# A change to a kernel

A Trainium2 kernel in Tile. Each change is traced through the code before it is run; then its result is given, and at the end why.

## The inputs

From the reference program:

~~~python
kernel_name = 'mk_cond_resid_d1_seqx_r2_c37050'
_drawn_inputs = setup_inputs
def setup_inputs(seed: int=0):
    np.random.seed(seed)
    _w = jnp.asarray
    def _rec_inputs():
        import jax
        import jax.numpy as jnp
        _rk = jax.random.key(seed)
        x = 7.22e-05 + 1 * jax.random.normal(jax.random.fold_in(_rk, 1), (8, 512, 1024), jnp.float32)
        _lenS = 512 - jax.random.randint(jax.random.fold_in(_rk, 7), (8,), 0, max(1, 512 // 4) + 1, jnp.int32)
        _lenS2 = 512 - jax.random.randint(jax.random.fold_in(_rk, 8), (8,), 0, max(1, 512 // 4) + 1, jnp.int32)
        cond_2048 = jax.random.bernoulli(jax.random.fold_in(_rk, 11), 0.5063, (8, 1024)).astype(jnp.float32)
        return (x, cond_2048)
    x, cond_2048 = _rec_inputs()
    def _L0_cond_setup():
        import jax, jax.numpy as jnp
        import numpy as np
        NH = 8
        NEG = -1e+30
        key = jax.random.key(seed)
        k1, k2, k3, k4 = jax.random.split(key, 4)
        B, D, T = (4, 512, 1024)
        x = jax.random.normal(k1, (B, D, T), dtype=jnp.float32)
        mask = jax.random.randint(k2, (B, T), 0, 2).astype(jnp.float32)
        lim = float(np.sqrt(6.0 / (D + D)))
        Wq = jax.random.uniform(k3, (D, D), dtype=jnp.float32, minval=-lim, maxval=lim)
        Wo = jax.random.uniform(k4, (D, D), dtype=jnp.float32, minval=-lim, maxval=lim)
        return {'x': x, 'mask': mask, 'Wq': Wq, 'Wo': Wo}
    _L0_cond_all = _L0_cond_setup()
    _L0_cond_in = {k: v for k, v in _L0_cond_all.items() if k in ('Wq', 'Wo')}
    del _L0_cond_all
    return {'x': x, 'cond_2048': cond_2048, 'L0_cond_Wq': _L0_cond_in['Wq'], 'L0_cond_Wo': _L0_cond_in['Wo']}
def setup_inputs(seed=0):
    import zlib
    import numpy as np
    out = dict(_drawn_inputs(seed))
    spreads = {}
    factors = {}
    for name, (base, spread) in spreads.items():
        noise = np.random.default_rng([zlib.crc32(name.encode()), seed]).standard_normal(out[name].shape)
        drawn = base * np.exp(spread * noise) if base else spread * noise
        out[name] = jnp.asarray(drawn.astype(out[name].dtype))
    for name, factor in factors.items():
        out[name] = (out[name] * factor).astype(out[name].dtype)
    return out
~~~

## The kernel

This version passes the check below.

~~~python
import math
from collections import deque
from contextlib import ExitStack
import concourse.bass as bass
import concourse.tile as tile
from concourse import mybir
from concourse.masks import make_identity
from concourse._compat import with_exitstack
F32 = mybir.dt.float32
AF = mybir.ActivationFunctionType
ALU = mybir.AluOpType
PSUM = bass.MemoryType.PSUM
DRAM = bass.MemoryType.DRAM
NH = 8
NEG = -1e30
BIG = 3.0e38
@with_exitstack
def kernel_body(
    ctx: ExitStack,
    tc: tile.TileContext,
    x: bass.AP,
    mask: bass.AP,
    wq: bass.AP,
    wo: bass.AP,
    out: bass.AP,
):
    nc = tc.nc
    B, D, T = x.shape
    P = 128
    DK = D // NH
    SCALE = 1.0 / math.sqrt(DK)
    ND = D // P
    NT = T // P
    NB = 512
    NN = T // NB
    G = NB // P
    const = ctx.enter_context(tc.tile_pool(name="const", bufs=1))
    sb = ctx.enter_context(tc.tile_pool(name="sb", bufs=2))
    ps = ctx.enter_context(tc.tile_pool(name="ps", bufs=2, space=PSUM))
    dr = ctx.enter_context(tc.tile_pool(name="dr", bufs=2, space=DRAM))
    ident = const.tile([P, P], F32, name="ident")
    make_identity(nc, ident)
    wqT = const.tile([P, ND, D], F32, name="wqT")
    woT = const.tile([P, ND, D], F32, name="woT")
    def bank(name):
        return ps.tile([P, NB], F32, tag="t", name=name, bufs=3)
    turns = [0]
    def evict(dst, src):
        turns[0] += 1
        if turns[0] % 2:
            nc.scalar.copy(dst, src)
        else:
            nc.vector.tensor_copy(dst, src)
    xs, cqs, ncs, npens = {}, {}, {}, {}
    def load_batch(b):
        xs[b] = []
        for c in range(ND):
            xt = sb.tile([P, T], F32, tag="x", name=f"x_{b}_{c}", bufs=2 * ND)
            nc.sync.dma_start(xt, x[b, c * P : (c + 1) * P, :])
            xs[b].append(xt)
        cq = sb.tile([P, NT], F32, tag="cq", name=f"cq_{b}")
        with nc.allow_non_contiguous_dma(reason="a column of the mask"):
            nc.sync.dma_start(cq, mask[b].rearrange("(t p) -> p t", p=P))
        n = sb.tile([P, T], F32, tag="nc", name=f"nc_{b}")
        nc.sync.dma_start(n, mask[b].partition_broadcast(P))
        npen = sb.tile([P, T], F32, tag="npen", name=f"npen_{b}")
        nc.gpsimd.tensor_scalar(npen, n, -1.0, NEG, ALU.add, ALU.mult)
        nc.gpsimd.tensor_scalar(n, n, -SCALE, None, ALU.mult)
        cqs[b], ncs[b], npens[b] = cq, n, npen
    def load_weights(w, wT, nm):
        wn = sb.tile([P, ND, D], F32, tag="eT", name=f"{nm}_n")
        nc.sync.dma_start(wn, w.rearrange("(c p) d -> p c d", p=P))
        for dc in range(ND):
            pt = bank(f"{nm}_t{dc}")
            for ec in range(ND):
                nc.tensor.transpose(
                    pt[:, ec * P : (ec + 1) * P], wn[:, ec, dc * P : (dc + 1) * P], ident
                )
            evict(wT[:, dc, :], pt)
    pairs = {}
    def prep_tasks(b, pr):
        qT = sb.tile([P, T], F32, tag="qT", name=f"qT_{b}_{pr}")
        kT = sb.tile([P, T], F32, tag="kT", name=f"kT_{b}_{pr}")
        v = sb.tile([P, NT, P], F32, tag="v", name=f"v_{b}_{pr}", bufs=3)
        pairs[b, pr] = (qT, kT, v)
        pq = {}
        def project(n, dcs):
            cols = slice(n * NB, (n + 1) * NB)
            if dcs[0] == 0:
                pq[n] = bank(f"pq_{b}_{pr}_{n}")
            for dc in dcs:
                nc.tensor.matmul(
                    pq[n],
                    wqT[:, dc, pr * P : (pr + 1) * P],
                    xs[b][dc][:, cols],
                    start=(dc == 0),
                    stop=(dc == ND - 1),
                )
            if dcs[-1] < ND - 1:
                return
            nc.vector.tensor_copy(qT[:, cols], pq.pop(n))
            nc.gpsimd.tensor_tensor(kT[:, cols], qT[:, cols], ncs[b][:, cols], ALU.mult)
        def values(g):
            pv = bank(f"pv_{b}_{pr}_{g}")
            for i in range(G):
                t = g * G + i
                nc.tensor.transpose(pv[:, i * P : (i + 1) * P], qT[:, t * P : (t + 1) * P], ident)
            evict(v[:, g * G : (g + 1) * G, :].rearrange("p a b -> p (a b)"), pv)
        tasks = [
            lambda n=n, h=h: project(n, list(range(h * ND // 2, (h + 1) * ND // 2)))
            for n in range(NN)
            for h in range(2)
        ]
        return tasks + [lambda g=g: values(g) for g in range(NT // G)]
    ss, ls, eTs, sums, avs, rbs, cTs = {}, {}, {}, {}, {}, {}, {}
    def scores(u):
        b, pr, qc = u
        qT, kT, _ = pairs[b, pr]
        nm = "%d_%d_%d" % u
        s = [ps.tile([P, T], F32, tag="s", name=f"s_{nm}_{j}") for j in range(2)]
        for n in range(NN):
            for j in range(2):
                h = slice(j * DK, (j + 1) * DK)
                nc.tensor.matmul(
                    s[j][:, n * NB : (n + 1) * NB],
                    qT[h, qc * P : (qc + 1) * P],
                    kT[h, n * NB : (n + 1) * NB],
                    start=True,
                    stop=True,
                )
        ss[u] = s
        ls[u] = [None, None]
        if qc % G == 0:
            sums[b, pr, qc // G] = sb.tile([P, 2, G], F32, tag="sum", name=f"sum_{nm}", bufs=3)
    def logits(u, j):
        b, pr, qc = u
        nm = "%d_%d_%d_%d" % (*u, j)
        l = sb.tile([P, T], F32, tag="l", name=f"l_{nm}", bufs=4)
        least = sb.tile([P, 1], F32, tag="least", name=f"least_{nm}", bufs=4)
        nc.vector.tensor_tensor_reduce(
            l, ss[u][j], npens[b], cqs[b][:, qc : qc + 1], BIG, ALU.add, ALU.min, least
        )
        ls[u][j] = (l, least)
    def exponents(u, j):
        b, pr, qc = u
        l, least = ls[u][j]
        acc = sums[b, pr, qc // G]
        nc.scalar.activation(
            l, l, AF.Exp, bias=least, scale=-1.0, accum_out=acc[:, j, qc % G : qc % G + 1]
        )
    def turn(u, j, g):
        b, pr, qc = u
        half = (b, pr, qc // G)
        if half not in eTs:
            eTs[half] = sb.tile([P, 2, NT, NB], F32, tag="eT", name="eT_%d_%d_%d" % half)
        e = ls[u][j][0]
        pt = bank("pt_%d_%d_%d_%d_%d" % (*u, j, g))
        for i in range(G):
            k = g * G + i
            nc.tensor.transpose(pt[:, i * P : (i + 1) * P], e[:, k * P : (k + 1) * P], ident)
        q = qc % G
        evict(
            eTs[half][:, j, g * G : (g + 1) * G, q * P : (q + 1) * P],
            pt.rearrange("p (a b) -> p a b", a=G),
        )
    def shares(half):
        b, pr, hf = half
        nm = "%d_%d_%d" % half
        acc = sums.pop(half)
        pt = bank(f"pr_{nm}")
        nc.tensor.transpose(pt[: 2 * G, :P], acc.rearrange("p a b -> p (a b)"), ident)
        ri = sb.tile([2 * G, P], F32, tag="ri", name=f"ri_{nm}")
        nc.vector.reciprocal(ri, pt[: 2 * G, :P])
        row = dr.tile([2, NB], F32, tag="row", name=f"row_{nm}")
        nc.sync.dma_start(row.rearrange("j (g p) -> (j g) p", p=P), ri)
        rb = sb.tile([P, NB], F32, tag="rb", name=f"rb_{nm}")
        for j in range(2):
            nc.sync.dma_start(rb[j * DK : (j + 1) * DK, :], row[j].partition_broadcast(DK))
        rbs[half] = rb
    def attend(half, k):
        b, pr, hf = half
        nm = "%d_%d_%d" % half
        v = pairs[b, pr][2]
        if k == 0:
            avs[half] = ps.tile([P, NB], F32, tag="av", name=f"av_{nm}", bufs=1)
        av = avs[half]
        for j in range(2):
            h = slice(j * DK, (j + 1) * DK)
            nc.tensor.matmul(
                av[h, :], v[:, k, h], eTs[half][:, j, k, :], start=(k == 0), stop=(k == NT - 1)
            )
        if k < NT - 1:
            return
        if hf == 0:
            cTs[b, pr] = sb.tile([P, T], F32, tag="cT", name=f"cT_{b}_{pr}", bufs=ND + 2)
        nc.vector.tensor_tensor(
            cTs[b, pr][:, hf * NB : (hf + 1) * NB], av, rbs.pop(half), ALU.mult
        )
        del avs[half], eTs[half]
        if hf == NN - 1 and pr == ND - 1:
            extra.extend(
                lambda ec=ec, n=n, h=h: output(b, ec, n, h)
                for ec in range(ND)
                for n in range(NN)
                for h in range(2)
            )
    pos = {}
    def output(b, ec, n, h):
        cols = slice(n * NB, (n + 1) * NB)
        if h == 0:
            pos[b, ec, n] = bank(f"po_{b}_{ec}_{n}")
        po = pos[b, ec, n]
        for dc in range(h * ND // 2, (h + 1) * ND // 2):
            nc.tensor.matmul(
                po,
                woT[:, dc, ec * P : (ec + 1) * P],
                cTs[b, dc][:, cols],
                start=(dc == 0),
                stop=(dc == ND - 1),
            )
        if h == 0:
            return
        o = sb.tile([P, NB], F32, tag="o", name=f"o_{b}_{ec}_{n}", bufs=3)
        nc.vector.tensor_tensor(o, po, xs[b][ec][:, cols], ALU.add)
        nc.gpsimd.dma_start(out[b, ec * P : (ec + 1) * P, cols], o)
    extra = deque()
    order = [(b, pr) for b in range(B) for pr in range(ND)]
    units = [(b, pr, qc) for b, pr in order for qc in range(NT)]
    with tc.manual_schedule():
        load_weights(wq, wqT, "wq")
        load_batch(0)
        for task in prep_tasks(*order[0]):
            task()
        load_weights(wo, woT, "wo")
        attending = deque()
        for i in range(len(units) + 2 * G):
            new = units[i] if i < len(units) else None
            old = units[i - 1] if 1 <= i <= len(units) else None
            if new:
                b, pr, qc = new
                if qc == 0:
                    if pr == 2 and b + 1 < B:
                        load_batch(b + 1)
                    nxt = order.index((b, pr)) + 1
                    if nxt < len(order):
                        extra.extend(prep_tasks(*order[nxt]))
                scores(new)
            for t in range(4):
                j, g = divmod(t, 2)
                if old:
                    turn(old, j, g)
                if new and g == 0:
                    logits(new, j)
                if new and g == 1:
                    exponents(new, j)
                if t % 2 == 0 and attending:
                    attend(*attending.popleft())
                if t % 2 == 1 and extra:
                    extra.popleft()()
            if old and old[2] % G == G - 1:
                half = (old[0], old[1], old[2] // G)
                shares(half)
                attending.extend((half, k) for k in range(NT))
            if old:
                del ls[old], ss[old]
        while extra:
            extra.popleft()()
_INS = ['x', 'cond_2048', 'L0_cond_Wq', 'L0_cond_Wo']
_OUTS = [((8, 512, 1024), 'float32')]
def kernel(**inputs):
    import numpy as _np
    import concourse.bacc as _bacc
    import concourse.tile as _tile
    from concourse import mybir as _mybir
    from concourse.bass_utils import run_bass_kernel_spmd as _run
    nc = _bacc.Bacc("TRN2", target_bir_lowering=False, num_devices=1)
    arrays, args = {}, []
    for name in _INS:
        a = _np.ascontiguousarray(inputs[name])
        arrays[f"in_{name}_dram"] = a
        args.append(nc.dram_tensor(f"in_{name}_dram", a.shape, _mybir.dt.from_np(a.dtype), kind="ExternalInput").ap())
    for i, (shape, dtype) in enumerate(_OUTS):
        dt = _mybir.dt.from_np(_np.dtype(dtype))
        args.append(nc.dram_tensor(f"out_{i}_dram", shape, dt, kind="ExternalOutput").ap())
    with _tile.TileContext(nc) as tc:
        kernel_body(tc, *args)
    r = _run(nc, [arrays], core_ids=[0])
    got = tuple(r.results[0][f"out_{i}_dram"] for i in range(len(_OUTS)))
    return got[0]
~~~

## The check

Each version is built for the chip and then run in the instruction-level simulator with its race detector on. The run must end, and the outputs must be finite and agree with the reference within bounds. A version can fail by a data race, a semaphore race, a deadlock, NaN or inf, wrong values, a read of memory that it has not written, or a refusal by the build. The simulator fills memory that was never written with NaN and refuses most reads of bytes that still belong to an earlier tile. Tile gives a tile its slot at its first write; tiles of one tag take their slots in the order in which the code first writes them, while other ready work may be reordered; a deadlock over slots is found when the kernel is built. The race detector takes semaphore waits and drains, with what follows from them, as order. Queue order serves between TensorE's matmuls and transposes, except in the row-tile case below; on another engine it does not order a compute instruction's write after an earlier compute instruction's read, whatever the distance. It also counts as data races, when nothing orders them, two engines on one PSUM bank and 32-partition quadrant, reads included; two matmuls from different row tiles of one tiling mode into one bank and quadrant; and two Pool instructions in which different Q7 cores both read or both write the same 16 partitions, the cores being counted from each operand's start partition. A wait on an engine's compute instruction covers its earlier compute instructions. Most reads of SBUF or PSUM bytes last written under another tensor's name are refused, padding included.

## Change 1, to the kernel above

~~~diff
--- before.py
+++ after.py
@@ -14,6 +14,7 @@
 NH = 8
 NEG = -1e30
 BIG = 3.0e38
+Q = 32
 @with_exitstack
 def kernel_body(
     ctx: ExitStack,
@@ -34,6 +35,7 @@
     NB = 512
     NN = T // NB
     G = NB // P
+    A = P // Q
     const = ctx.enter_context(tc.tile_pool(name="const", bufs=1))
     sb = ctx.enter_context(tc.tile_pool(name="sb", bufs=2))
     ps = ctx.enter_context(tc.tile_pool(name="ps", bufs=2, space=PSUM))
@@ -43,32 +45,31 @@
     wqT = const.tile([P, ND, D], F32, name="wqT")
     woT = const.tile([P, ND, D], F32, name="woT")
     def bank(name):
-        return ps.tile([P, NB], F32, tag="t", name=name, bufs=3)
-    turns = [0]
-    def evict(dst, src):
-        turns[0] += 1
-        if turns[0] % 2:
-            nc.scalar.copy(dst, src)
-        else:
-            nc.vector.tensor_copy(dst, src)
+        return ps.tile([P, NB], F32, tag="t", name=name, bufs=4)
     xs, cqs, ncs, npens = {}, {}, {}, {}
     def load_batch(b):
         xs[b] = []
         for c in range(ND):
-            xt = sb.tile([P, T], F32, tag="x", name=f"x_{b}_{c}", bufs=2 * ND)
+            xt = sb.tile([P, T], F32, tag="x", name=f"x_{b}_{c}", bufs=ND)
             nc.sync.dma_start(xt, x[b, c * P : (c + 1) * P, :])
             xs[b].append(xt)
+    def load_mask(b):
         cq = sb.tile([P, NT], F32, tag="cq", name=f"cq_{b}")
         with nc.allow_non_contiguous_dma(reason="a column of the mask"):
             nc.sync.dma_start(cq, mask[b].rearrange("(t p) -> p t", p=P))
-        n = sb.tile([P, T], F32, tag="nc", name=f"nc_{b}")
-        nc.sync.dma_start(n, mask[b].partition_broadcast(P))
+        n = sb.tile([P, NB], F32, tag="nc", name=f"nc_{b}")
+        for r in range(2):
+            nc.sync.dma_start(
+                n[r * DK : (r + 1) * DK, :],
+                mask[b, r * NB : (r + 1) * NB].partition_broadcast(DK),
+            )
+        nc.gpsimd.tensor_scalar(n, n, -SCALE, None, ALU.mult)
         npen = sb.tile([P, T], F32, tag="npen", name=f"npen_{b}")
-        nc.gpsimd.tensor_scalar(npen, n, -1.0, NEG, ALU.add, ALU.mult)
-        nc.gpsimd.tensor_scalar(n, n, -SCALE, None, ALU.mult)
+        nc.sync.dma_start(npen, mask[b].partition_broadcast(P))
+        nc.gpsimd.tensor_scalar(npen, npen, -1.0, NEG, ALU.add, ALU.mult)
         cqs[b], ncs[b], npens[b] = cq, n, npen
     def load_weights(w, wT, nm):
-        wn = sb.tile([P, ND, D], F32, tag="eT", name=f"{nm}_n")
+        wn = sb.tile([P, ND, D], F32, tag="r", name=f"{nm}_n")
         nc.sync.dma_start(wn, w.rearrange("(c p) d -> p c d", p=P))
         for dc in range(ND):
             pt = bank(f"{nm}_t{dc}")
@@ -76,195 +77,231 @@
                 nc.tensor.transpose(
                     pt[:, ec * P : (ec + 1) * P], wn[:, ec, dc * P : (dc + 1) * P], ident
                 )
-            evict(wT[:, dc, :], pt)
-    pairs = {}
+            if dc % 2:
+                nc.scalar.copy(wT[:, dc, :], pt)
+            else:
+                nc.vector.tensor_copy(wT[:, dc, :], pt)
+    q2s, k2s, v4s = {}, {}, {}
     def prep_tasks(b, pr):
-        qT = sb.tile([P, T], F32, tag="qT", name=f"qT_{b}_{pr}")
-        kT = sb.tile([P, T], F32, tag="kT", name=f"kT_{b}_{pr}")
-        v = sb.tile([P, NT, P], F32, tag="v", name=f"v_{b}_{pr}", bufs=3)
-        pairs[b, pr] = (qT, kT, v)
-        pq = {}
-        def project(n, dcs):
+        nm = f"{b}_{pr}"
+        qT = sb.tile([P, T], F32, tag="qT", name=f"qT_{nm}", bufs=1)
+        v = sb.tile([P, 2, NT, DK], F32, tag="v", name=f"v_{nm}", bufs=1)
+        def project(n):
             cols = slice(n * NB, (n + 1) * NB)
-            if dcs[0] == 0:
-                pq[n] = bank(f"pq_{b}_{pr}_{n}")
-            for dc in dcs:
+            pq = bank(f"pq_{nm}_{n}")
+            for dc in range(ND):
                 nc.tensor.matmul(
-                    pq[n],
+                    pq,
                     wqT[:, dc, pr * P : (pr + 1) * P],
                     xs[b][dc][:, cols],
                     start=(dc == 0),
                     stop=(dc == ND - 1),
                 )
-            if dcs[-1] < ND - 1:
+            nc.scalar.copy(qT[:, cols], pq)
+            if n < NN - 1:
                 return
-            nc.vector.tensor_copy(qT[:, cols], pq.pop(n))
-            nc.gpsimd.tensor_tensor(kT[:, cols], qT[:, cols], ncs[b][:, cols], ALU.mult)
+            for h in range(2):
+                rows = slice(h * DK, (h + 1) * DK)
+                q2 = sb.tile([P, T], F32, tag="q2", name=f"q2_{nm}_{h}", bufs=3)
+                nc.sync.dma_start(q2[0:DK, :], qT[rows, :])
+                nc.sync.dma_start(q2[DK:P, 0:NB], qT[rows, NB:T])
+                nc.sync.dma_start(q2[DK:P, NB:T], qT[rows, 0:NB])
+                k2 = sb.tile([P, NB], F32, tag="k2", name=f"k2_{nm}_{h}", bufs=3)
+                nc.gpsimd.tensor_tensor(k2, q2[:, 0:NB], ncs[b], ALU.mult)
+                q2s[b, pr, h], k2s[b, pr, h] = q2, k2
         def values(g):
-            pv = bank(f"pv_{b}_{pr}_{g}")
+            pv = bank(f"pv_{nm}_{g}")
             for i in range(G):
                 t = g * G + i
                 nc.tensor.transpose(pv[:, i * P : (i + 1) * P], qT[:, t * P : (t + 1) * P], ident)
-            evict(v[:, g * G : (g + 1) * G, :].rearrange("p a b -> p (a b)"), pv)
-        tasks = [
-            lambda n=n, h=h: project(n, list(range(h * ND // 2, (h + 1) * ND // 2)))
-            for n in range(NN)
-            for h in range(2)
-        ]
+            nc.scalar.copy(
+                v[:, :, g * G : (g + 1) * G, :].rearrange("p h t d -> p t h d"),
+                pv.rearrange("p (t h d) -> p t h d", t=G, h=2),
+            )
+            if g < NT // G - 1:
+                return
+            vd = dr.tile([2, P, NT * DK], F32, tag="vd", name=f"vd_{nm}")
+            for h in range(2):
+                nc.sync.dma_start(vd[h], v[:, h, :, :].rearrange("p t d -> p (t d)"))
+            for h in range(2):
+                v4 = sb.tile([P, A, NT * DK], F32, tag="v4", name=f"v4_{nm}_{h}", bufs=2)
+                v4s[b, pr, h] = v4
+                if h == 0:
+                    spread(b, pr, 0, vd)
+                else:
+                    later[b, pr] = lambda: spread(b, pr, 1, vd)
+        tasks = [lambda n=n: project(n) for n in range(NN)]
         return tasks + [lambda g=g: values(g) for g in range(NT // G)]
-    ss, ls, eTs, sums, avs, rbs, cTs = {}, {}, {}, {}, {}, {}, {}
+    later = {}
+    def spread(b, pr, h, vd):
+        for a in range(A):
+            nc.sync.dma_start(
+                v4s[b, pr, h][a * Q : (a + 1) * Q, :, :],
+                vd[h].rearrange("(g i) n -> i g n", i=Q),
+            )
+    es, rs, sums, tes, rbs, cTs, avs = {}, {}, {}, {}, {}, {}, {}
     def scores(u):
-        b, pr, qc = u
-        qT, kT, _ = pairs[b, pr]
-        nm = "%d_%d_%d" % u
-        s = [ps.tile([P, T], F32, tag="s", name=f"s_{nm}_{j}") for j in range(2)]
-        for n in range(NN):
-            for j in range(2):
-                h = slice(j * DK, (j + 1) * DK)
-                nc.tensor.matmul(
-                    s[j][:, n * NB : (n + 1) * NB],
-                    qT[h, qc * P : (qc + 1) * P],
-                    kT[h, n * NB : (n + 1) * NB],
-                    start=True,
-                    stop=True,
-                )
-        ss[u] = s
-        ls[u] = [None, None]
-        if qc % G == 0:
-            sums[b, pr, qc // G] = sb.tile([P, 2, G], F32, tag="sum", name=f"sum_{nm}", bufs=3)
-    def logits(u, j):
-        b, pr, qc = u
-        nm = "%d_%d_%d_%d" % (*u, j)
-        l = sb.tile([P, T], F32, tag="l", name=f"l_{nm}", bufs=4)
+        b, pr, h, c = u
+        nm = "%d_%d_%d_%d" % u
+        q2, k2 = q2s[b, pr, h], k2s[b, pr, h]
+        s = ps.tile([P, T], F32, tag="s", name=f"s_{nm}")
+        for r in range(2):
+            at = (c * P + r * NB) % T
+            nc.tensor.matmul(
+                s[:, r * NB : (r + 1) * NB],
+                q2[r * DK : (r + 1) * DK, at : at + P],
+                k2[r * DK : (r + 1) * DK, :],
+                start=True,
+                stop=True,
+            )
+        if c == 0:
+            sums[b, pr, h] = sb.tile([P, NT], F32, tag="sum", name=f"sum_{nm}")
+            rs[b, pr, h] = sb.tile([P, T // Q, NT, Q], F32, tag="r", name=f"r_{nm}")
+        e = sb.tile([P, T], F32, tag="e", name=f"e_{nm}", bufs=4)
         least = sb.tile([P, 1], F32, tag="least", name=f"least_{nm}", bufs=4)
         nc.vector.tensor_tensor_reduce(
-            l, ss[u][j], npens[b], cqs[b][:, qc : qc + 1], BIG, ALU.add, ALU.min, least
+            e, s, npens[b], cqs[b][:, c : c + 1], BIG, ALU.add, ALU.min, least
         )
-        ls[u][j] = (l, least)
-    def exponents(u, j):
-        b, pr, qc = u
-        l, least = ls[u][j]
-        acc = sums[b, pr, qc // G]
         nc.scalar.activation(
-            l, l, AF.Exp, bias=least, scale=-1.0, accum_out=acc[:, j, qc % G : qc % G + 1]
+            e, e, AF.Exp, bias=least, scale=-1.0, accum_out=sums[b, pr, h][:, c : c + 1]
         )
-    def turn(u, j, g):
-        b, pr, qc = u
-        half = (b, pr, qc // G)
-        if half not in eTs:
-            eTs[half] = sb.tile([P, 2, NT, NB], F32, tag="eT", name="eT_%d_%d_%d" % half)
-        e = ls[u][j][0]
-        pt = bank("pt_%d_%d_%d_%d_%d" % (*u, j, g))
-        for i in range(G):
-            k = g * G + i
-            nc.tensor.transpose(pt[:, i * P : (i + 1) * P], e[:, k * P : (k + 1) * P], ident)
-        q = qc % G
-        evict(
-            eTs[half][:, j, g * G : (g + 1) * G, q * P : (q + 1) * P],
-            pt.rearrange("p (a b) -> p a b", a=G),
+        es[u] = e
+    def turn(u):
+        b, pr, h, c = u
+        nc.vector.transpose(
+            rs[b, pr, h][:, :, c, :], es.pop(u).rearrange("p (b j) -> p b j", j=Q)
         )
-    def shares(half):
-        b, pr, hf = half
-        nm = "%d_%d_%d" % half
-        acc = sums.pop(half)
+    def shares(head):
+        b, pr, h = head
+        nm = "%d_%d_%d" % head
+        acc = sums.pop(head)
+        ri = sb.tile([P, NT], F32, tag="ri", name=f"ri_{nm}")
+        nc.vector.reciprocal(ri, acc)
         pt = bank(f"pr_{nm}")
-        nc.tensor.transpose(pt[: 2 * G, :P], acc.rearrange("p a b -> p (a b)"), ident)
-        ri = sb.tile([2 * G, P], F32, tag="ri", name=f"ri_{nm}")
-        nc.vector.reciprocal(ri, pt[: 2 * G, :P])
-        row = dr.tile([2, NB], F32, tag="row", name=f"row_{nm}")
-        nc.sync.dma_start(row.rearrange("j (g p) -> (j g) p", p=P), ri)
-        rb = sb.tile([P, NB], F32, tag="rb", name=f"rb_{nm}")
-        for j in range(2):
-            nc.sync.dma_start(rb[j * DK : (j + 1) * DK, :], row[j].partition_broadcast(DK))
-        rbs[half] = rb
-    def attend(half, k):
-        b, pr, hf = half
-        nm = "%d_%d_%d" % half
-        v = pairs[b, pr][2]
-        if k == 0:
-            avs[half] = ps.tile([P, NB], F32, tag="av", name=f"av_{nm}", bufs=1)
-        av = avs[half]
-        for j in range(2):
-            h = slice(j * DK, (j + 1) * DK)
-            nc.tensor.matmul(
-                av[h, :], v[:, k, h], eTs[half][:, j, k, :], start=(k == 0), stop=(k == NT - 1)
-            )
-        if k < NT - 1:
+        nc.tensor.transpose(pt[:NT, :P], ri, ident)
+        rt = sb.tile([NT, P], F32, tag="rt", name=f"rt_{nm}")
+        nc.scalar.copy(rt, pt[:NT, :P])
+        row = dr.tile([NT, P], F32, tag="row", name=f"row_{nm}")
+        nc.sync.dma_start(row, rt)
+        if h == 0:
+            rbs[b, pr] = sb.tile([P, T], F32, tag="rb", name=f"rb_{nm}", bufs=1)
+        nc.sync.dma_start(
+            rbs[b, pr][h * DK : (h + 1) * DK, :],
+            row.rearrange("t p -> (t p)").partition_broadcast(DK),
+        )
+    def attend(head, part):
+        b, pr, h = head
+        nm = "%d_%d_%d" % head
+        v4, r = v4s[head], rs[head]
+        if part == 0:
+            avs[head] = [bank(f"av_{nm}_{a}") for a in range(A)]
+        av = avs[head]
+        for g in range(part * A // 2, (part + 1) * A // 2):
+            for t in range(NT):
+                m = t % 2
+                for a in range(A):
+                    nc.tensor.matmul(
+                        av[a][m * DK : (m + 1) * DK, 0 : NT * Q],
+                        v4[a * Q : (a + 1) * Q, g, t * DK : (t + 1) * DK],
+                        r[a * Q : (a + 1) * Q, A * t + g, :, :].rearrange("p c j -> p (c j)"),
+                        start=(g == 0 and t < 2),
+                        stop=(g == A - 1 and t >= NT - 2),
+                    )
+        if part == 0:
             return
-        if hf == 0:
-            cTs[b, pr] = sb.tile([P, T], F32, tag="cT", name=f"cT_{b}_{pr}", bufs=ND + 2)
-        nc.vector.tensor_tensor(
-            cTs[b, pr][:, hf * NB : (hf + 1) * NB], av, rbs.pop(half), ALU.mult
-        )
-        del avs[half], eTs[half]
-        if hf == NN - 1 and pr == ND - 1:
-            extra.extend(
-                lambda ec=ec, n=n, h=h: output(b, ec, n, h)
-                for ec in range(ND)
-                for n in range(NN)
-                for h in range(2)
-            )
-    pos = {}
-    def output(b, ec, n, h):
+        rows = slice(h * DK, (h + 1) * DK)
+        if h == 0:
+            tes[b, pr] = [
+                sb.tile([P, NT, A, Q], F32, tag=f"te{m}", name=f"te{m}_{nm}", bufs=1)
+                for m in range(2)
+            ]
+            cTs[b, pr] = [
+                sb.tile([P, NB], F32, tag="cT", name=f"cT_{nm}_{n}", bufs=10) for n in range(NN)
+            ]
+        te = tes[b, pr]
+        for a in range(A):
+            for m in range(2):
+                nc.scalar.copy(
+                    te[m][rows, :, a, :],
+                    av[a][m * DK : (m + 1) * DK, 0 : NT * Q].rearrange("p (c j) -> p c j", j=Q),
+                )
+        del avs[head], rs[head]
+        flat = [te[m].rearrange("p c a j -> p (c a j)") for m in range(2)]
+        for n in range(NN):
+            cols = slice(n * NB, (n + 1) * NB)
+            nc.gpsimd.tensor_tensor(
+                flat[0][rows, cols], flat[0][rows, cols], flat[1][rows, cols], ALU.add
+            )
+            nc.gpsimd.tensor_tensor(
+                cTs[b, pr][n][rows, :], flat[0][rows, cols], rbs[b, pr][rows, cols], ALU.mult
+            )
+        if h == 1 and pr == ND - 1:
+            outs.extend(lambda ec=ec, n=n: output(b, ec, n) for n in range(NN) for ec in range(ND))
+    def output(b, ec, n):
+        nm = f"{b}_{ec}_{n}"
         cols = slice(n * NB, (n + 1) * NB)
-        if h == 0:
-            pos[b, ec, n] = bank(f"po_{b}_{ec}_{n}")
-        po = pos[b, ec, n]
-        for dc in range(h * ND // 2, (h + 1) * ND // 2):
+        xr = sb.tile([P, NB], F32, tag="xr", name=f"xr_{nm}")
+        nc.sync.dma_start(xr, x[b, ec * P : (ec + 1) * P, cols])
+        po = bank(f"po_{nm}")
+        for dc in range(ND):
             nc.tensor.matmul(
                 po,
                 woT[:, dc, ec * P : (ec + 1) * P],
-                cTs[b, dc][:, cols],
+                cTs[b, dc][n],
                 start=(dc == 0),
                 stop=(dc == ND - 1),
             )
-        if h == 0:
-            return
-        o = sb.tile([P, NB], F32, tag="o", name=f"o_{b}_{ec}_{n}", bufs=3)
-        nc.vector.tensor_tensor(o, po, xs[b][ec][:, cols], ALU.add)
+        o = sb.tile([P, NB], F32, tag="o", name=f"o_{nm}")
+        nc.scalar.copy(o, po)
+        nc.gpsimd.tensor_tensor(o, o, xr, ALU.add)
         nc.gpsimd.dma_start(out[b, ec * P : (ec + 1) * P, cols], o)
-    extra = deque()
     order = [(b, pr) for b in range(B) for pr in range(ND)]
-    units = [(b, pr, qc) for b, pr in order for qc in range(NT)]
+    heads = [(b, pr, h) for b, pr in order for h in range(2)]
+    preps, outs = deque(), deque()
     with tc.manual_schedule():
         load_weights(wq, wqT, "wq")
+        load_mask(0)
         load_batch(0)
         for task in prep_tasks(*order[0]):
             task()
         load_weights(wo, woT, "wo")
-        attending = deque()
-        for i in range(len(units) + 2 * G):
-            new = units[i] if i < len(units) else None
-            old = units[i - 1] if 1 <= i <= len(units) else None
-            if new:
-                b, pr, qc = new
-                if qc == 0:
-                    if pr == 2 and b + 1 < B:
+        last = None
+        for i in range(len(heads) + 1):
+            head = heads[i] if i < len(heads) else None
+            before = heads[i - 1] if i else None
+            if head:
+                b, pr, h = head
+                if h == 0:
+                    if pr == ND - 1 and b + 1 < B:
+                        load_mask(b + 1)
                         load_batch(b + 1)
                     nxt = order.index((b, pr)) + 1
                     if nxt < len(order):
-                        extra.extend(prep_tasks(*order[nxt]))
-                scores(new)
-            for t in range(4):
-                j, g = divmod(t, 2)
-                if old:
-                    turn(old, j, g)
-                if new and g == 0:
-                    logits(new, j)
-                if new and g == 1:
-                    exponents(new, j)
-                if t % 2 == 0 and attending:
-                    attend(*attending.popleft())
-                if t % 2 == 1 and extra:
-                    extra.popleft()()
-            if old and old[2] % G == G - 1:
-                half = (old[0], old[1], old[2] // G)
-                shares(half)
-                attending.extend((half, k) for k in range(NT))
-            if old:
-                del ls[old], ss[old]
-        while extra:
-            extra.popleft()()
+                        preps.extend(prep_tasks(*order[nxt]))
+                elif (b, pr) in later:
+                    pass
+            for s in range(NT // 2):
+                for c in (2 * s, 2 * s + 1):
+                    if head:
+                        scores((*head, c))
+                    if last:
+                        turn(last)
+                    last = (*head, c) if head else None
+                if s == 0 and before:
+                    shares(before)
+                if s in (1, 2) and before:
+                    attend(before, s - 1)
+                    if s == 2 and before[2] == 0:
+                        later.pop(before[:2])()
+                if s in (0, 3):
+                    if preps:
+                        preps.popleft()()
+                        if preps and head[2] == 1 and s == 0:
+                            preps.popleft()()
+                    if outs and not (head and head[2] == 0):
+                        outs.popleft()()
+        while outs:
+            outs.popleft()()
 _INS = ['x', 'cond_2048', 'L0_cond_Wq', 'L0_cond_Wo']
 _OUTS = [((8, 512, 1024), 'float32')]
 def kernel(**inputs):
~~~

### Trace

1. The hunks, in order.
 - `Q = 32` and `A = P // Q` (4) are new.
 - `bank` goes from 3 to 4 slots of tag "t"; `evict` is removed.
 - Tag "x" drops to 4 slots; the mask moves to `load_mask`, with `n` [128,512] and `npen` loaded separately. The weights stage in tag "r".
 - `prep_tasks`: `qT` and `v` have one slot; new `q2`, `k2` (3 slots each), DRAM `vd`, `v4` (2 slots), `later`.
 - `scores`: K = 64 row tiles into the two banks of `s`; new tiles `e`, `r`.
 - `turn` becomes a 32x32 VectorE transpose into `r`.
 - `shares` takes the reciprocal first; `rb` has one slot.
 - `attend`: 32-row tiles into four banks, new `te0`/`te1` (one slot each), `cT` as two [128,512] tiles per pair with `bufs=10`.
 - `output` reloads x into `xr`; the main loop has new queues `preps` and `outs`.

2. PSUM. "s" takes 2 slots x 2 banks = 4, "t" takes 4 x 1 = 4, and "av" is gone. That is 8 of 8 banks.

3. SBUF, per partition. Constants: 512 + 8192 + 8192 = 16896. x 16384, nc 4096, npen 8192, r 2 x 32768 = 65536, qT 4096, v 4096, q2 12288, k2 6144, v4 16384, e 16384, te 8192, rb 4096, cT 20480, xr 4096, o 4096, rt 1024. The sum is 212480. The small tiles (cq 2, sum 2, least 4, ri 2), at 32 bytes each, add 320, giving 212800. The limit is about 208 KiB. It fits narrowly at that padding.

4. Does `scores` pair query and key rightly? Rows 64..127 of `q2` hold qT rotated by 512. For c = 3, r = 1, `at` = (384 + 512) % 1024 = 896, which holds query 384. `k2` row block 1 holds keys 512..1023, and `n` block 1 holds their mask. For c = 7, r = 1, `at` = 1408 % 1024 = 384, which holds query 896. Row tiles r = 0 and 1 write different banks, as the Trainium skill's PSUM page requires of row tiles. Closed.

5. Does `attend` index `r` and `v4` alike? After the transpose, `r[a*32+j, b, c, i]` is the exponent of query c*128 + a*32 + i and key b*32 + j. With b = 4t+g the key is t*128 + g*32 + j. `v4[a*32+j, g, t*64+d]` is vd row g*32+j, chunk t, the same key. Each `a` has its own bank, and m picks quadrants 0-1 or 2-3, so `start=(g == 0 and t < 2)` clears each half once. `te` is laid out (c a j), which is the query order. Values agree.

6. `later`: can a `v4` slot be filled too soon or never? In iteration (b,pr,1), s = 0, `values(1)` writes the next pair's h = 0 tile, whose slot is freed by `attend((b,pr,0), 1)` at s = 2. The DMA waits on SP. `rb` was queued earlier, by `shares` at s = 0, and those matmuls depend on nothing behind the wait. An `xr` load behind it merely delays. Closed for this tag.

7. "t" banks across the two halves of `attend`: part 0 takes four banks at s = 1 and part 1 returns them at s = 2; no `bank` call lies between. They are returned by `nc.scalar.copy(te[m][rows, :, a, :], ...)`, so their release depends on `te` having a slot.

8. Are ten `cT` slots enough? Each pair writes two tiles at h == 0, so batch 0 fills 8. They are read by `output`, queued in the order `for n in range(NN) for ec in range(ND)`: out0-3 read the n = 0 tiles of all pairs, out4-7 the n = 1 tiles. The queue fills in iteration (1,0,0), s = 2.
 Pops need `not (head and head[2] == 0)`, so in batch 1 only h = 1 iterations pop, one at s = 0 and one at s = 3:
 - (1,0,1): out0, out1. At s = 2, `attend((1,0,0), 1)` writes cT tiles 9 and 10. All ten slots are taken.
 - (1,1,1): s = 0 out2. At s = 2, `attend((1,1,0), 1)` writes tiles 11 and 12. At s = 3, out3.
 - (1,2,1): out4, out5. (1,3,1): out6, out7.
 Tile 11 needs an n = 0 tile of batch 0, all held until out3, one step later. Tile 12 needs an n = 1 tile, held until out7, in iteration (1,3,1). Tiles 9 and 10 are held until batch 1's own outputs.

9. Could reordering run out3..out7 early and save it? out3 might be moved ahead, since the te copies of (1,1,0) do not wait for `cT` and free its banks. out4 precedes (1,2,1)'s `attend` in tag "t" and might also run. out5 does not: its `po` bank is first written after the four `av` banks of head (1,2,0), taken at (1,2,1), s = 1.
 Those banks are released by ACT copies into pair (1,2)'s `te0`/`te1`, which have `bufs=1`. That slot is freed only when Pool has finished pair (1,1)'s adds and multiplies, including `nc.gpsimd.tensor_tensor(cTs[b, pr][n][rows, :], ...)` with n = 1, h = 0, which is tile 12. Tile 12 waits for out5..out7. The cycle is: tile 12 -> out5 -> a "t" bank -> te copy of (1,2,0) -> te slot -> tile 12. First writes within a tag keep code order, so no reordering opens it.

10. Remaining places, briefly. `q2` and `k2`: the second `k2` of the next pair, at (b,pr,0), s = 3, reuses head (b,pr,0)'s older slot after its last `scores` (c = 6, 7, issued just before); closed. "x" with 4 slots: `load_batch(b+1)` at pr = 3 follows the last projection of batch b, done during pr = 2; closed.
 Pool operands with `rows` 64..127 start at partition 64, so cores 0-3 serve partitions that cores 4-7 serve in the 128-partition `k2` product that follows. Nothing printed orders that pair, so a Pool race is possible; it would show only in a run.

11. Weighing: the slot cycle of steps 8 and 9 is fixed by the loop counts, occurs on every schedule, and is met when the kernel is built, before any simulated access. The Pool overlap of step 10 comes behind it. The narrow SBUF sum of step 3 is the one thing that could refuse the build earlier, and it fits. The forecast is a deadlock over the `cT` slots in batch 1.

Verdict before the run: it deadlocks (chance of passing: 4 in 100).

### Result

The version passed the check. It also gave the right result on a Trainium2 chip.

## Why change 1 passed

A near version deadlocked:

~~~text
DeadlockException: Deadlock detected!
Tile cT_1_1_0_0_2995 (needed by I-3006, InstTensorTensor from kernel.py::235) is waiting for a slot of tag 'cT' of pool 'sb' (bufs=10); all of that tag's slots are held by cT_0_0_0_0_497, cT_0_0_0_1_498, cT_0_1_0_0_991, cT_0_1_0_1_992, cT_0_2_0_0_1485, cT_0_2_0_1_1486, cT_0_3_0_0_1996, cT_0_3_0_1_1997, cT_1_0_0_0_2490, cT_1_0_0_1_2491.
Tile rb_1_2_0_3311 (needed by I-3312, InstDMACopy from kernel.py::188) is waiting for a slot of tag 'rb' of pool 'sb' (bufs=1); all of that tag's slots are held by rb_1_1_0_2806.
[cut]
~~~

From that version to this one:

~~~diff
--- before.py
+++ after.py
@@ -297,7 +297,7 @@
                     if preps:
                         preps.popleft()()
-                        if preps and head and head[2] == 1:
+                        if preps and head[2] == 1 and s == 0:
                             preps.popleft()()
-                    elif outs:
+                    if outs and not (head and head[2] == 0):
                         outs.popleft()()
         while outs:
~~~

The tight place is tag "cT", `bufs=10`. After batch 0 and pair (1,0), all ten slots are full. `output(b, ec, n)` reads `cTs[b, dc][n]` for every `dc`, and `outs` runs n = 0 for ec 0 to 3 first, so the fourth output frees four slots together.

`if outs and not (head and head[2] == 0)` pops at s = 0 and s = 3 of each h = 1 iteration: out0, out1 in (1,0,1), out2, out3 in (1,1,1). out3 follows the `attend` that writes tiles 11 and 12, but its bank needs only te copies of (1,1,0), whose te slot was freed by pair (1,0). So its matmuls can go ahead, and the four slots serve tiles 11 to 14. out7 does the same for tiles 15 and 16 in (1,3,1).

The near version's `elif outs` popped only when `preps` was empty: once per pair, at s = 3 of h = 1. out3 then came in (1,3,1), two pairs too late. The message shows it: `cT_1_1_0_0_2995` waits, with all eight batch 0 tiles and both of pair (1,0) holding slots. `rb_1_2_0_3311` waits on `rb_1_1_0_2806`, whose multiplies need that tile. The rest of the cycle likely runs through the one-slot te tiles and tag "t". The rule is slot order at first write, given with the check.

The trace in hindsight. Step 8 went wrong at "Tile 12 needs an n = 1 tile, held until out7". It tied a slot to the matching n, but all 64 `cT` tiles (8 batches, 4 pairs, 2 halves) share one tag, and its own line says out0-3 read the n = 0 tiles of all pairs. Listing the free slots after out3 gives four, enough for tiles 11 to 14. Step 9 rightly let out3 move ahead, then built its cycle on tile 12 waiting for out5 to out7; that wait does not exist.

Step 6 names the wrong owner: the next pair's h = 0 `v4` takes the slot of (b,pr-1,1), already read in the previous iteration; `later` makes (b,pr,1) take that of (b,pr,0).

Step 10's Pool race is not in the passing version. The sum in step 3 recounts correctly.

To carry over. When consumers of a shared slot tag are queued among later producers, count how many slots each consumer's last read frees, for any later tile of the tag, and check that this consumer can run before the waiting producer.
